# A change to a kernel

A Trainium2 kernel in raw Bass. Each change is traced through the code before it is run; then its result is given, and at the end why.

## The inputs

The reference program's inputs, by name, type and shape:

~~~text
x: float32 [6250, 256]
src: int32 [100000]
dst: int32 [100000]
edge_weight: float32 [100000]
L0_gnn_W0: float32 [256, 256]
L0_gnn_b0: float32 [256]
L0_gnn_g0: float32 [256]
L0_gnn_beta0: float32 [256]
L0_gnn_W1: float32 [256, 256]
L0_gnn_b1: float32 [256]
L0_gnn_g1: float32 [256]
L0_gnn_beta1: float32 [256]
L0_ffn_Wr: float32 [256, 8]
L0_ffn_br: float32 [8]
L0_ffn_ln_g: float32 [8, 256]
L0_ffn_ln_b: float32 [8, 256]
L0_ffn_W1: float32 [8, 256, 1024]
L0_ffn_b1: float32 [8, 1024]
L0_ffn_W2: float32 [8, 1024, 256]
L0_ffn_b2: float32 [8, 256]
L1_gnn_W_self: float32 [256, 256]
L1_gnn_b_self: float32 [256]
L1_gnn_W_msg: float32 [256, 256]
L1_gnn_b_msg: float32 [256]
L1_gnn_ln_gamma: float32 [256]
L1_gnn_ln_beta: float32 [256]
L1_ffn_attention_mask: float32 [8, 1, 1, 512]
L1_ffn_wr: float32 [256, 1]
L1_ffn_br: float32 [1]
L1_ffn_w1: float32 [256, 1024]
L1_ffn_b1: float32 [1024]
L1_ffn_w2: float32 [1024, 256]
L1_ffn_b2: float32 [256]
~~~

## The kernel

This version passes the check below. Parts that the changes do not touch are left out, as marked.

~~~python
from contextlib import ExitStack
import numpy as np
import concourse.bass as bass
from concourse import mybir
ALU = mybir.AluOpType
ACT = mybir.ActivationFunctionType
AX = mybir.AxisListType.X
F32 = mybir.dt.float32
BF16 = mybir.dt.bfloat16
F16 = mybir.dt.float16
U16 = mybir.dt.uint16
I32 = mybir.dt.int32
P = 128
N = 6250
D = 256
KB = D // P
H = 1024
HB = H // P
NT = -(-N // P)
LAST = N - (NT - 1) * P
E = 100000
EC = 784
EROWS = E // EC
ETAIL = E - EROWS * EC
EU = 7
GROUPS = 4
SU = GROUPS * EU
HALF, QUARTERS = 4, 4
CH = EC
PLAN = HALF * QUARTERS
PIECES = -(-(E // P + NT) // (2 * PLAN)) * 2 * PLAN
QW = CH
BLOCK = 112
BLOCKS = CH // BLOCK
SE = 7
FLYING = 7
SENT = 392
PLACED = EC - SENT
# ... lines 39 to 44 stand in the diff
EX = 8
TOP = 2
FT = 256
MOE_TILES = (TOP * N + EX * (FT - 1)) // FT
KEEP = N // 2 - 1
MOD_TILES = -(-KEEP // FT)
MOD_COLS = MOD_TILES * FT // P
EPS = 1e-5
ROUNDS, WAYS = 4, 15
U = 7
STEPS = NT // U
TWICE = 64 + NT
assert CH % SU == 0 and CH * P >= E and BLOCKS * BLOCK == CH and BLOCK < P and CH < 1 << 10
assert PLACED == MID and PLACED % U == 0
assert STEPS * U == NT and MOE_TILES % 2 == 0
class Chain:
    def __init__(self, eng, sem):
        self.eng, self.sem, self.n, self.base = eng, sem, 0, 0
    def done(self, ins):
        ins.then_inc(self.sem, 1)
        self.n += 1
# ... lines 66 to 71 left out
        self.start, self.per, self.base = self.n, per, i * per
    def leave(self, iterations):
        assert self.n - self.start == self.per, (self.n - self.start, self.per)
        self.n, self.base = self.start + iterations * self.per, 0
# ... lines 76 to 78 left out
def rows(dram, t, n=P):
    return dram[t * P:t * P + n, :]
def tiles(dram, a, b):
    return dram[a * P:b * P, :].rearrange("(t p) d -> p t d", p=P)
class Program:
    def __init__(self, nc, ctx):
        self.nc, self.ctx, self.names, self.stage = nc, ctx, 0, ""
    def sb(self, name, shape, dt=F32, ctx=None):
        return (ctx or self.ctx).enter_context(self.nc.sbuf_tensor(self.stage + name, shape, dt))
    def ps(self, name, shape, ctx):
        return ctx.enter_context(self.nc.psum_tensor(self.stage + name, shape, F32))
    def sem(self, name, ctx):
        return self.nc.alloc_semaphore(self.stage + name)
def sort_edges_and_normalize(p, io, dram):
    nc = p.nc
    with ExitStack() as ctx:
        key = [p.sb(f"key{k}", [P, EC], I32, ctx) for k in range(2)]
        weight = p.edge_weight[:, 0:EC]
        win_i = p.sb("win_i", [P, EC], I32, ctx)
        win = p.sb("win", [P, EC], F16, ctx)
        mask = p.sb("mask", [P, U, EC], F16, ctx)
        ones_row = p.plan[:, 0:MID // 2].bitcast(F16)
        pos = p.sb("pos", [P, EC], F32, ctx)
        pos_i = p.sb("pos_i", [P, EC], I32, ctx)
# ... lines 103 to 109 stand in the diff
        strip = p.sb("strip", [P, NT - 1 + TWICE], F16, ctx)
        chosen = p.sb("chosen", [TWICE, NT], F16, ctx)
        total = p.sb("total", [P, 4], F32, ctx)
        full, start = (total[:, k:k + 1] for k in range(1, 3))
        room = p.acc[:].rearrange("p t d -> p (t d)")
        fill = room[:, 0:2 * QW].bitcast(I32)
        zero = room[:, 2 * QW:2 * QW + 4 * D]
        wload = room[:, 2 * QW + 4 * D:2 * QW + 4 * D + 4 * KB * D].rearrange("p (k b d) -> p k b d", k=4, b=KB)
        xb = p.xb
        norm = RowNorm(p, ctx, p.norm_end)
        spare = p.sb("spare", [P, 2 * U + 1], F32, ctx)
        used = 2 * QW + 4 * D + 4 * KB * D
        hot = room[:, used:used + U * (CH + 3 * P) // 2].bitcast(F16).rearrange("p (b c) -> p b c", b=U)
        used += U * (CH + 3 * P) // 2
        base = room[:, used:used + EC // 2].bitcast(F16)
        used += EC // 2
        edge_col, edge_lane = (p.edge_weight[:, k * PLACED:(k + 1) * PLACED] for k in range(2))
        edge_high, edge_low = (p.edge_row[:, k * PLACED:(k + 1) * PLACED].bitcast(F32) for k in range(2))
        numbers = p.edge_local[:, 0:CH // 2].bitcast(F16)
# ... lines 129 to 134 left out
        s_dve, s_addr, s_fill, s_prefill = s("s_dve"), s("s_addr"), s("s_fill"), s("s_prefill")
        s_zero, s_xpad, s_x, s_xnout = s("s_zero"), s("s_xpad"), s("s_x"), s("s_xnout")
        scatter = Scatter(p, ctx, dram["table0"], addr[0], rec[0].unsqueeze(2))
# ... lines 138 to 148 left out
        runs = [(0, 0, SENT, bank, (0, 1, 2, 0, 1, 2, 3)), (0, SENT, EC, bank, (0, 1, 2, 0, 1, 2, 3)),
                (1, 0, EC, pair, (0, 1, 2, 0, 1, 2, 1))]
        AHEAD = 2
        @block.gpsimd
        def _(pool):
# ... lines 154 to 160 left out
            nc.gpsimd.affine_select(out=p.ident[:], in_=p.ident[:], compare_op=ALU.not_equal, fill=1.0, base=0,
                                    pattern=[[-1, P]], channel_multiplier=1).then_inc(s_const, 1)
            nc.gpsimd.affine_select(out=p.before[:], in_=p.before[:], compare_op=ALU.is_gt, fill=0.0, base=0,
                                    pattern=[[1, P]], channel_multiplier=-1).then_inc(s_const, 1)
            nc.gpsimd.affine_select(out=p.upto[:], in_=p.upto[:], compare_op=ALU.is_ge, fill=0.0, base=0,
# ... lines 166 to 172 left out
            pool.wait_ge(s_prefill, 32)
# ... lines 174 to 191 left out
                        nc.scalar.activation(hot[:, j, CH + part * P:CH + (part + 1) * P],
                                             hot[:, j, CH + 2 * P:CH + 3 * P], ACT.Copy,
                                             scale=value[:, bass.ds(n, 1)]).then_inc(s_scaled, 1)
            act.wait_ge(s_placed, U + PLACED + 2)
            nc.scalar.activation(p.edge_local[:, 0:CH].rearrange("p (b c) -> p b c", b=2),
                                 placed[0][:, :, 0:CH // 2], ACT.Copy, scale=float(LOW)).then_inc(s_whole, 1)
        @block.sync
        def _(sp):
            def load(out, source, sem):
                for a, b in ((0, EVEN), (EVEN, EROWS)):
                    sp.dma_start(out[a:b, :], source[a * EC:b * EC].rearrange("(p c) -> p c", c=EC)).then_inc(sem, 16)
                sp.dma_start(out[EROWS:EROWS + 1, 0:ETAIL],
                             source[EROWS * EC:E].rearrange("(a c) -> a c", a=1)).then_inc(sem, 16)
            sp.wait_ge(s_keyfill, 1)
            load(key[0], io["src"], s_keys0)
            sp.wait_ge(s_keyfill, 2)
            load(key[1], io["dst"], s_keys1)
            sp.wait_ge(s_keyfill, 3)
# ... lines 210 to 216 stand in the diff
            sp.wait_ge(s_zero, 1)
            zeros = 0
            for name in ("moe_in", "moe_out"):
                flat = dram[name].rearrange("(g r) d -> g (r d)", r=4)
                total = flat.shape[0]
                first = 0 if name.endswith("in") else total - P // 4
                for g in range(first, total, P):
                    n = min(P, total - g)
                    sp.dma_start(flat[g:g + n, :], zero[0:n, :]).then_inc(s_zero, 16)
                    zeros += 1
            send_steps(sp, norm.made(), dram["xn"], xb, s_xnout)
            sp.wait_ge(s_xnout, 16 * STEPS)
            small = 0
            with nc.allow_non_contiguous_dma("small parameters"):
                for dst, source in p.small:
                    sp.dma_start(dst, source).then_inc(s_small, 16)
                    small += 1
            sp.wait_ge(s_small, 16 * small)
            sp.wait_ge(s_zero, 1 + 16 * zeros)
        @block.tensor
        def _(pe):
# ... lines 238 to 273 left out
            for k in range(4):
                for kb in range(KB):
# ... lines 276 to 278 left out
                    for jb in range(KB):
                        last = nc.tensor.transpose(psw[n % 2][:, jb * P:(jb + 1) * P],
                                                   wload[:, k, jb, kb * P:(kb + 1) * P], p.ident[:])
                    last.then_inc(s_wT, 1)
# ... lines 283 to 300 left out
        def _(dve):
            c = Chain(dve, s_dve)
            M = TWICE
            def count(k):
# ... lines 305 to 315 left out
                nc.vector.tensor_copy(full[0:M, :], running[0:M, EC - 1:EC]).then_inc(s_full, 1)
# ... lines 317 to 356 left out
            def address(k, part):
                nc.vector.scalar_tensor_tensor(out=addr[k][:, part], in0=lane[:, part], scalar=float(QW),
# ... lines 359 to 368 left out
            nc.vector.memset(weight, 0.0).then_inc(s_keyfill, 1)
            nc.vector.memset(fill, NONE << KEYBITS).then_inc(s_fill, 1)
# ... lines 371 to 376 left out
            c.done(nc.vector.memset(chosen[:], 0.0))
            c.done(nc.vector.memset(before_twice, 0.0))
            c.settle()
            for k in (NT - 1, M - 1):
                c.done(nc.vector.memset(strip[:, k:k + 1], 1.0))
            for k in range(U):
                nc.vector.memset(spare[:, k:k + 1], 0.0).then_inc(s_counted, 1)
                nc.vector.memset(spare[:, U + k:U + k + 1], 0.0).then_inc(s_placed, 1)
            nc.vector.memset(spare[:, 2 * U:2 * U + 1], 0.0).then_inc(s_pos, 1)
            dve.wait_ge(s_const, 3)
            c.done(nc.vector.tensor_copy(before[:], p.before[:]))
            for a in (0, M - NT):
                c.done(nc.vector.tensor_copy(before_twice[:, a:a + NT], p.before[0:NT, 0:NT]))
            c.done(nc.vector.tensor_copy(chosen[0:NT, :], p.ident[0:NT, 0:NT]))
            c.done(nc.vector.tensor_scalar(chosen[M - NT:M, :], p.ident[M - NT:M, M - NT:M], float(LOW), None, ALU.mult))
            c.settle()
            nc.vector.memset(spare[:, 0:1], 0.0).then_inc(s_tools, 1)
            dve.wait_ge(s_keys0, 48)
# ... lines 395 to 401 stand in the diff
            places(part)
            address(0, part)
            rank(1)
            part = slice(SENT, EC)
            places(part)
            c.done(nc.vector.tensor_copy(edge_lane, lane[:, part]))
            c.done(nc.vector.tensor_copy(edge_col, win_i[:, part]))
            c.link(nc.vector.tensor_single_scalar(pos_i[:, part], rec[0][:, part], LOWBITS, ALU.arith_shift_right))
            c.done(nc.vector.tensor_single_scalar(lane[:, part], rec[0][:, part], LOW - 1, ALU.bitwise_and))
            c.done(nc.vector.tensor_scalar(edge_high, pos_i[:, part], -float(NONE << (KEYBITS - LOWBITS)), None, ALU.add))
            c.settle()
            c.link(nc.vector.tensor_copy(edge_low, lane[:, part]))
            tile_numbers(1)
            c.link(nc.vector.tensor_tensor(rec[1], local[:], key[0][:], ALU.bitwise_or))
            count(1)
            rank(2)
            places(slice(0, EC))
            address(1, slice(0, EC))
# ... lines 420 to 448 left out
class RowNorm:
    def __init__(self, p, ctx, room=None):
        self.p = p
        tag = f"n{p.names}"
        p.names += 1
        sizes = {"stats": [P, NT, 6], "mean": [P, NT], "half": [P, NT], "var": [P, NT], "rstd": [P, NT], "shift": [P, NT]}
        self.stats, self.mean, self.half, self.var, self.rstd, self.shift = room.rooms if room else (
            p.sb(tag + name, size, F32, ctx) for name, size in sizes.items())
        self.rooms = (self.stats, self.mean, self.half, self.var, self.rstd, self.shift)
        self.s_var = p.sem(tag + "s_var", ctx)
        self.s_std = p.sem(tag + "s_std", ctx)
        self.s_shift, self.s_by_dve, self.s_by_act = (p.sem(tag + x, ctx) for x in ("s_shift", "s_by_dve", "s_by_act"))
    def take(self, row, t):
        return self.p.nc.vector.bn_stats(self.stats[:, bass.ds(t, 1), :].rearrange("p a s -> p (a s)"), row)
# ... lines 463 to 509 left out
def send_steps(sp, made, dram, buf, sem):
    with sp.Fori(0, STEPS) as i:
        for counted, per in made:
            sp.wait_ge(counted, per * i + per)
        sp.dma_start(dram[bass.ds(P * U * i, P * U), :].rearrange("(t p) d -> p t d", p=P),
                     buf[:, bass.ds(U * i, U), 0:D]).then_inc(sem, 16)
class Binning:
    def __init__(self, p, ctx, bins, chunks):
        self.p, self.bins, self.chunks = p, bins, chunks
        tag = f"b{p.names}"
        p.names += 1
        self.count = p.sb(tag + "count", [P, bins], F32, ctx)
        self.start = p.sb(tag + "start", [P, bins], F32, ctx)
        self.total = p.sb(tag + "total", [P, 2 * bins + 2], F32, ctx)
        self.total_i = p.sb(tag + "total_i", [P, bins + 1], I32, ctx)
        self.full = p.sb(tag + "full", [P, bins + 1], F32, ctx)
        self.cum = p.sb(tag + "cum", [P, bins], F32, ctx)
        self.onesb = p.sb(tag + "onesb", [P, bins], F32, ctx)
        self.ended = p.sb(tag + "ended", [P, chunks], F32, ctx)
        self.ps = p.ps(tag + "ps", [P, 512], ctx)
        self.psrow = p.ps(tag + "psrow", [P, 1024], ctx)
        self.s_count = p.sem(tag + "s_count", ctx)
        self.s_sums = p.sem(tag + "s_sums", ctx)
        self.s_whole = p.sem(tag + "s_whole", ctx)
        self.s_cum = p.sem(tag + "s_cum", ctx)
        self.s_ended = p.sem(tag + "s_ended", ctx)
        self.s_row = p.sem(tag + "s_row", ctx)
    def products(self, pe, k, count, s_count):
        p, nc, B = self.p, self.p.nc, self.bins
# ... lines 539 to 546 left out
        for a in range(0, self.chunks, 512):
            n = min(512, self.chunks - a)
            last = nc.tensor.matmul(self.psrow[0:1, a:a + n], p.ones[0:B, 0:1], self.ended[0:B, a:a + n],
                                    start=True, stop=True)
        last.then_inc(self.s_row, 1)
    def starts(self, dve, c, k, shift, chunk):
        p, nc, B = self.p, self.p.nc, self.bins
# ... lines 554 to 570 left out
    def table(self, dve, c, k, row):
        p, nc, B, M = self.p, self.p.nc, self.bins, self.chunks
# ... lines 573 to 577 left out
        c.link(nc.vector.tensor_scalar(row[0:1, 0:M], self.psrow[0:1, 0:M], float(B - 1), None, ALU.min))
# ... lines 579 to 582 left out
def sum_over_edges(p, source, order, weighted, table, own=None, centre=()):
    nc, v = p.nc, p.nc.vector
    with ExitStack() as ctx:
        cols = D if weighted else D + 1
        fields = 2 if weighted else 1
        got = p.sb("got", [P, SU, cols], F32, ctx)
        onehot = p.sb("onehot", [P, QUARTERS * HALF, P], F32, ctx)
        spare = p.sb("spare", [P, 4], F32, ctx)
# ... lines 591 to 605 left out
        if own is not None:
            own_rhs, own_biases = own
            own_row, own_flip = p.sb("own_row", [P, 2, D], F32, ctx), p.sb("own_flip", [P, 2, D], F32, ctx)
            own_bias = p.rec1[0:1, 0:D // 2, :].rearrange("a c f -> a (c f)").bitcast(F32)
# ... lines 610 to 616 left out
        if table is not None:
# ... lines 618 to 623 left out
            raw = take(CH * fields).bitcast(I32).rearrange("p (q a) -> p q a", a=fields)
            dense = [take(CH) for k in range(fields)]
            dense_flip = [take(BLOCKS * P, BLOCK) for k in range(fields)]
# ... lines 627 to 632 left out
            local_i = spot[:, 0:CH].bitcast(I32)
            ended, counts, groups = (spot[0:NT, a:a + n] for a, n in
                                     ((CH, PIECES), (CH + PIECES, P), (CH + PIECES + P, CH // EU)))
            row_i = room[0:1, at:at + PIECES].bitcast(I32)
            at += PIECES
            cell, cell_i = p.sb("cell", [P, 5], F32, ctx), p.sb("cell_i", [P, 2], I32, ctx)
            s_raw, s_dve, s_table, s_dense, s_ended, s_started, s_tiles, s_turned, s_kept_flip, s_low, s_high = (
                s("u_" + x) for x in ("s_raw", "s_dve", "s_table", "s_dense", "s_ended", "s_started", "s_tiles", "s_turned",
                                      "s_kept_flip", "s_low", "s_high"))
            s_pick, s_picked, s_plan, s_placed, s_zeroed = (
                s("u_" + x) for x in ("s_pick", "s_picked", "s_plan", "s_placed", "s_zeroed"))
            early = 2 * fields * CH
            parts = [(0, 512), (512, PIECES)]
            count_row = banks[1][0:1, PIECES - 512:PIECES - 512 + CH // EU]
        block = ctx.enter_context(nc.Block())
        STEP = 2 * PLAN
        STEPE = PIECES // STEP
        PER = STEP // HALF
        assert STEPE > NT // 2
        def over_steps(eng, step):
            if own is None:
                with eng.Fori(0, STEPE) as i:
                    step(i, 0)
            else:
                with eng.Fori(0, NT // 2) as i:
                    step(i, 2)
                for i in range(NT // 2, STEPE):
                    step(i, NT % 2 if i == NT // 2 else 0)
# ... lines 661 to 667 stand in the diff
                    freed[:, bass.ds(GROUPS * i, GROUPS)], (mybir.EngineType.SP,), min_val=0, max_val=PIECES // HALF,
                    skip_runtime_bounds_check_because="the table counts groups of four pieces, from one up")
                for h in range(GROUPS):
                    if not (isinstance(i, int) and h < 2):
                        sp.wait_ge(s_sum, at_least_one(sp, used[h], PIECES // HALF))
                        sp.sem_inc(s_free, 1)
                    gate(sp, s_got[h], 16 * EU * i + 16 * EU, s_landed)
            step(0)
            with sp.Fori(1, CH // SU) as i:
                step(i)
        @block.scalar
        def _(act):
            if table is not None:
                for k in range(fields):
                    act.wait_ge(s_turned, k + 1)
                    for a, n, bank in ((0, 512, 6), (512, BLOCKS * P - 512, 7)):
                        nc.scalar.activation(dense_flip[k][:, a:a + n], banks[bank][0:BLOCK, 0:n],
                                             ACT.Copy).then_inc(s_kept_flip, 1)
# ... lines 686 to 720 left out
        def _(pool):
            if not weighted:
                pool.wait_ge(s_ready, 1)
            if table is not None:
# ... lines 725 to 733 left out
        def _(pe):
            if table is not None:
# ... lines 736 to 739 left out
                def turn(k):
                    for b in range(BLOCKS):
                        last = nc.tensor.transpose(banks[6 + b // 4][0:BLOCK, b % 4 * P:(b % 4 + 1) * P],
                                                   dense[k][:, b * BLOCK:(b + 1) * BLOCK], p.ident[:])
                    last.then_inc(s_turned, 1)
                pe.wait_ge(s_dense, fields)
                turn(0)
                pe.wait_ge(s_started, 2)
                for half, (a, b) in enumerate(parts):
                    last = nc.tensor.matmul(banks[4 + half][:, 0:b - a], counts, ended[:, a:b], start=True, stop=True)
                last.then_inc(s_low, 1)
# ... lines 751 to 755 left out
                for k in range(fields):
# ... lines 757 to 759 left out
                for b in range(BLOCKS):
                    first, end = BLOCK * b, BLOCK * b + reach[b]
                    for k in range(fields):
                        for half, (a, z) in enumerate(parts):
                            lo, hi = max(first, a), min(end, z)
                            if lo < hi:
                                last = nc.tensor.matmul(banks[2 * k + half][:, lo - a:hi - a], dense_flip[k][:, b * P:(b + 1) * P],
                                                        pick[b][:, lo - first:hi - first], start=False,
                                                        stop=(b == BLOCKS - 1 or (half == 0 and end >= z)))
                last.then_inc(s_picked, 1)
                for half, (a, b) in enumerate(parts):
                    last = nc.tensor.matmul(banks[6 + half][:, 0:b - a], counts, started[:, a:b], start=True, stop=True)
                last.then_inc(s_high, 1)
                pe.wait_ge(s_plan, 3)
            pe.wait_ge(s_ready, 1)
            def step(i, owns):
                for k in range(PER):
# ... lines 777 to 787 left out
                    for j in range(HALF):
# ... lines 789 to 792 left out
                        if n % (STEP // 2) == 3 and q < owns:
                            mm.then_inc(s_sum, 1)
                            pe.wait_ge(s_put, 2 * i + q + 1)
                            for kb in range(KB):
                                last = nc.tensor.transpose(ps_flip[q][:, kb * P:(kb + 1) * P],
                                                           own_row[:, q, kb * P:(kb + 1) * P], p.ident[:])
                            last.then_inc(s_flip, 1)
# ... lines 800 to 810 left out
        def _(dve):
            def unpack(c):
                dve.wait_ge(s_raw, 16)
                whole = p.edge_local[:, 0:CH]
                if not weighted:
                    c.link(v.tensor_tensor(whole, whole, raw[:, :, 0], ALU.add))
                    c.link(v.tensor_copy(raw[:, :, 0], whole))
                v.tensor_single_scalar(p.edge_row[:], raw[:, :, 0], (1 << KEYBITS) - 1, ALU.bitwise_and).then_inc(s_table, 1)
                c.link(v.tensor_single_scalar(local_i, raw[:, :, 0], KEYBITS, ALU.arith_shift_right))
                v.tensor_copy(dense[0], local_i).then_inc(s_dense, 1)
                if weighted:
                    v.tensor_copy(dense[1], raw[:, :, 1].bitcast(F32)).then_inc(s_dense, 1)
# ... lines 823 to 857 left out
            def plans(c):
# ... lines 859 to 867 left out
                last = numbers.rearrange("a (g q j) -> a g q j", q=QUARTERS, j=HALF)[:, :, :, HALF - 1]
                quarter = row_i[:, 0:PIECES // HALF].rearrange("a (g q) -> a g q", q=QUARTERS)
                c.link(v.tensor_scalar(quarter, last, 9363.0, None, ALU.mult))
# ... lines 871 to 888 left out
            def build(k, c, built):
# ... lines 890 to 893 left out
                if weighted:
                    ins.then_inc(s_built, 1)
                    dve.wait_ge(s_built, built)
                    weight = p.edge_weight[:, bass.ds(c, HALF)].unsqueeze(2).to_broadcast([P, HALF, P])
                    ins = v.tensor_tensor(out, out, weight, ALU.mult)
# ... lines 899 to 903 left out
            if table is not None:
# ... lines 905 to 911 left out
            v.memset(spare[:, 0:2], 0.0).then_inc(s_added[HALF - 1], 1)
            if table is None:
                v.memset(p.acc[:], 0.0).then_inc(s_added[HALF - 1], 1)
            else:
                v.memset(spare[:, 2:4], 0.0).then_inc(s_added[HALF - 1], 1)
                dve.wait_ge(s_zeroed, 3)
            with dve.Fori(0, PIECES // PLAN) as g:
                _, tile_regs = nc.values_load_multi_w_load_instructions(
                    p.tile_of[0][0:1, bass.ds(PLAN * g, PLAN)], (mybir.EngineType.DVE,),
                    min_val=0, max_val=NT - 1,
                    skip_runtime_bounds_check_because="the table counts the tiles that ended, and is cut at NT - 1")
# ... lines 923 to 933 left out
BANK = [0, 1, 2, 0, 1, 2, 3]
class Project:
    def __init__(self, p, ctx, rhs, cols, put, take, then):
        self.p, self.rhs, self.cols, self.put, self.take, self.then = p, rhs, cols, put, take, then
        n = len(rhs)
        self.slots = p.sb("pr_rows", [P, U, n, D], F32, ctx)
        self.flip = p.sb("pr_flip", [P, U, n * D], F32, ctx)
        self.spare = p.sb("pr_spare", [P, 6], F32, ctx)
        self.ps_flip = [p.ps(f"pr_psflip{i}", [P, 512], ctx) for i in range(4)]
        self.ps_out = [p.ps(f"pr_psout{i}", [P, 512], ctx) for i in range(4)]
        self.s_put, self.s_flip, self.s_copied, self.s_out, self.s_taken = (
            p.sem(f"pr_{x}", ctx) for x in ("s_put", "s_flip", "s_copied", "s_out", "s_taken"))
# ... lines 946 to 954 left out
    def dve(self, dve, c):
# ... lines 956 to 960 left out
        for k in range(3):
            p.nc.vector.memset(self.spare[:, k:k + 1], 0.0).then_inc(self.s_taken, 1)
# ... lines 963 to 980 left out
    def pe(self, pe):
        nc, n = self.p.nc, len(self.rhs)
        def flip(t, u):
            pe.wait_ge(self.s_put, n * t + n)
            pe.wait_ge(self.s_copied, t + 1)
            for k in range(n):
                for kb in range(KB):
                    last = nc.tensor.transpose(self.ps_flip[BANK[u]][:, (k * KB + kb) * P:(k * KB + kb + 1) * P],
                                               self.slots[:, u, k, kb * P:(kb + 1) * P], self.p.ident[:])
            last.then_inc(self.s_flip, 1)
        for t in range(self.FLIP):
            flip(t, t)
        def tile(t, u, more):
# ... lines 994 to 996 left out
            pe.wait_ge(self.s_taken, t + 1)
            for k in range(n):
                for kb in range(KB):
                    last = nc.tensor.matmul(self.ps_out[BANK[u]][:, 0:self.cols],
                                            self.flip[:, u, (k * KB + kb) * P:(k * KB + kb + 1) * P],
                                            self.rhs[k][kb], start=(k + kb == 0), stop=(k == n - 1 and kb == KB - 1))
            last.then_inc(self.s_out, 1)
        self.steps(pe, tile)
    def act(self, act):
        nc, n = self.p.nc, len(self.rhs)
        for k in range(3):
            nc.scalar.activation(self.spare[:, 3 + k:4 + k], self.p.eps[:], ACT.Copy).then_inc(self.s_copied, 1)
        def tile(t, u, more):
            act.wait_ge(self.s_flip, t + 1)
            nc.scalar.activation(self.flip[:, u, :], self.ps_flip[BANK[u]][:, 0:n * D], ACT.Copy).then_inc(self.s_copied, 1)
        self.steps(act, tile)
def last_index(pool, value):
    register = pool.alloc_register()
# ... lines 1015 to 1023 stand in the diff
            h = (c - first) // SE % FLYING
            if (c - first) % SE == 0 and sent[h]:
# ... lines 1026 to 1038 stand in the diff
    nc, v = p.nc, p.nc.vector
    with ExitStack() as ctx:
        deg, std = p.sb("g_deg", [P, NT], F32, ctx), p.sb("g_std", [P, NT], F32, ctx)
        norm2 = left or RowNorm(p, ctx)
        flip, scaled = p.sb("g_flip", [P, U, D], F32, ctx), p.sb("g_scaled", [P, U, D], F32, ctx)
        assert D == 16 * 16
        squares = p.sb("g_squares", [P, 2, D], F32, ctx)
        mixed = p.sb("g_mixed", [P, U, D], F32, ctx) if mean_of_edges else None
        if residual is not None:
            active, old = p.sb("g_active", [P, U, D], F32, ctx), p.sb("g_old", [P, U, D], F32, ctx)
        ps_flip = [p.ps(f"g_psflip{i}", [P, 512], ctx) for i in range(BANKS)]
        ps_out = [p.ps(f"g_psout{i}", [P, 512], ctx) for i in range(BANKS)]
        s = lambda name: p.sem("g_" + name, ctx)
        s_dve, s_put, s_flip, s_copied, s_out, s_square = (
            s(x) for x in ("s_dve", "s_put", "s_flip", "s_copied", "s_out", "s_square"))
        s_taken, s_std, s_rstd, s_scaled, s_active, s_summed, s_copy = (
            s(x) for x in ("s_taken", "s_std", "s_rstd", "s_scaled", "s_active", "s_summed", "s_copy"))
        s_old = [s(f"s_old{u}") for u in range(U)]
        if scatters is not None:
# ... lines 1058 to 1064 left out
        def _(pe):
            def turn(t):
# ... lines 1067 to 1071 left out
                for kb in range(KB):
                    last = nc.tensor.transpose(ps_flip[t % BANKS][:, kb * P:(kb + 1) * P], rows_in[:, kb * P:(kb + 1) * P],
                                               p.ident[:])
                last.then_inc(s_flip, 1)
            for t in range(FLIPS):
                turn(t)
            for t in range(NT):
# ... lines 1079 to 1085 left out
                for kb in range(KB):
                    last = nc.tensor.matmul(out, flip[:, t % U, kb * P:(kb + 1) * P], p.wT[:, wk, kb, :], start=False,
                                            stop=(kb == KB - 1))
                last.then_inc(s_out, 1)
        @block.scalar
        def _(act):
# ... lines 1092 to 1121 left out
            if residual is not None:
                norm2.root(act)
                if left is None:
# ... lines 1125 to 1128 left out
        def _(dve):
# ... lines 1130 to 1166 left out
            if residual is not None:
# ... lines 1168 to 1170 left out
                norm2.finish(dve, c, shift=left is not None and shift)
                if left is None:
# ... lines 1173 to 1190 left out
def route_to_experts(p):
    nc, v = p.nc, p.nc.vector
    with ExitStack() as outer:
        logits = p.sb("r_logits", [P, NT, EX], F32, outer)
        with ExitStack() as ctx:
# ... lines 1196 to 1206 left out
            def _(pe):
                def turn(t):
                    if t >= 4:
                        pe.wait_ge(s_copied, t - 3)
                    for kb in range(KB):
                        last = nc.tensor.transpose(ps_flip[t % 4][:, kb * P:(kb + 1) * P], p.acc[:, t, kb * P:(kb + 1) * P],
                                                   p.ident[:])
                    last.then_inc(s_flip, 1)
# ... lines 1215 to 1217 left out
                for kb in range(KB):
                    last = nc.tensor.matmul(ps_out[3][:, 0:P], p.ones[:], columns_in[:, kb, :], start=(kb == 0),
                                            stop=(kb == KB - 1))
                last.then_inc(s_total, 1)
                for t in range(NT):
# ... lines 1223 to 1229 left out
                    for kb in range(KB):
                        last = nc.tensor.matmul(ps_out[t % 4][:, 0:P], flip[:, t % U, kb * P:(kb + 1) * P],
                                                columns_in[:, kb, :], start=(kb == 0), stop=(kb == KB - 1))
                    last.then_inc(s_out, 1)
# ... lines 1234 to 1242 left out
            def _(dve):
# ... lines 1244 to 1247 left out
                wide = lambda ap: ap.unsqueeze(2).to_broadcast([P, NT, EX])
# ... lines 1249 to 1256 left out
                v.tensor_tensor(base[:], wide(norm.shift[:]), across(ps_out[3][:, 0:EX]), ALU.mult).then_inc(s_base, 1)
# ... lines 1258 to 1267 left out
        with ExitStack() as ctx:
# ... lines 1269 to 1278 left out
            def wide(ap):
# ... lines 1280 to 1288 left out
            def _(dve):
# ... lines 1290 to 1300 left out
                for k, hot in enumerate((hot0, hot1)):
                    c.link(v.tensor_reduce(top[k][:], values[:], AX, ALU.max))
                    c.link(v.tensor_tensor(tmp[:], values[:], wide(top[k][:]), ALU.is_equal))
                    c.link(v.tensor_tensor(tmp[:], tmp[:], expert[:], ALU.mult))
                    c.link(v.tensor_reduce(first[:], tmp[:], AX, ALU.min))
                    c.link(v.tensor_tensor(hot[:], expert[:], wide(first[:]), ALU.is_equal))
# ... lines 1307 to 1312 left out
                for hot in (hot0, hot1):
                    c.done(v.tensor_tensor(hot[:], hot[:], wide(valid[:]), ALU.mult))
# ... lines 1315 to 1327 left out
                b.table(dve, c, 0, p.tile_plan[:, :, 0])
# ... lines 1329 to 1335 left out
def dispatch(p, into, places, choices):
    nc = p.nc
    with ExitStack() as ctx:
# ... lines 1339 to 1348 left out
        def _(pool):
            limit = last_index(pool, places - 1)
            for t in range(NT):
# ... lines 1352 to 1356 left out
                for k in range(choices):
                    pool.indirect_dma_start(into[0:places, :], bass.IndirectOffsetOnAxis(ap=p.place_i[:, k, t:t + 1], axis=0),
                                            p.xb[:, t, :], None, bounds_check=limit,
# ... lines 1360 to 1410 left out
def ffn(p, source, result, count, weights, experts, func, scatters):
    nc, v = p.nc, p.nc.vector
    W1, W2, b1, b2 = weights
    with ExitStack() as ctx:
        wslots = 2 if experts else 1
        size = wslots * KB * H
        if experts:
            room = p.xb[:].rearrange("p t d -> p (t d)")
        else:
            room = p.sb("f_weights", [P, 2 * size], F32, ctx)
        w1 = room[:, 0:size].rearrange("p (s b h) -> p s b h", s=wslots, b=KB)
        w2 = room[:, size:2 * size].rearrange("p (s b d) -> p s b d", s=wslots, b=HB)
# ... lines 1423 to 1452 left out
        def _(sp):
# ... lines 1454 to 1490 left out
            def tile(t, k, uses, left):
                if left > 4:
# ... lines 1493 to 1495 left out
                if experts and left > 2:
                    plans = plan(t + 2, 2 if left > 3 else 1)
                    if left > 3:
# ... lines 1499 to 1511 left out
        def _(pe):
            def flip(t, k, uses):
                pe.wait_ge(s_x[k], 16 * uses + 16)
                for blk in range(2):
                    for kb in range(KB):
                        last = nc.tensor.transpose(ps_x[k][:, kb, blk * P:(blk + 1) * P],
                                                   xin[:, k, blk, kb * P:(kb + 1) * P], p.ident[:])
                last.then_inc(s_flip, 1)
# ... lines 1520 to 1550 left out
            def tile(t, k, uses, left):
                if left > 2:
                    flip(t + 2, k, uses + 1)
                for j in range(0, HB, 2):
                    if left > 1:
# ... lines 1556 to 1561 left out
        def _(act):
            def tile(t, k, uses, left):
# ... lines 1564 to 1572 left out
        def _(dve):
# ... lines 1574 to 1587 left out
            def tile(t, k, uses, left):
                if left > 2:
# ... lines 1590 to 1603 left out
def modulate_half(p, pair, out, wr, weights):
    nc, v = p.nc, p.nc.vector
    with ExitStack() as outer:
        weight = p.share[:, 0, :]
        W1, W2, b1, b2 = weights
        w1, w2 = p.sb("f_w1", [P, KB, H], F32, outer), p.sb("f_w2", [P, HB, D], F32, outer)
        token, home, share = p.place_i[:, 0, 0:MOD_COLS], p.place_i[:, 1, 0:MOD_COLS], p.share[:, 1, 0:MOD_COLS]
        s_weights, s_base, s_kept = (p.sem("h_" + n, outer) for n in ("s_weights", "s_base", "s_kept"))
        with ExitStack() as ctx:
# ... lines 1613 to 1620 left out
            def _(dve):
                for t in range(NT):
# ... lines 1623 to 1625 left out
                    v.scalar_tensor_tensor(out=junk[:], in0=p.xb[:, t, :], scalar=1.0, in1=wr, op0=ALU.mult, op1=ALU.mult,
                                           accum_out=weight[:, t:t + 1]).then_inc(s_dots, 1)
                dve.wait_ge(s_dots, NT)
                v.tensor_scalar(weight, weight, p.mod_br[:, 0:1], None, ALU.add).then_inc(s_dots, 1)
# ... lines 1630 to 1643 left out
                    sp.wait_ge(norm.s_by_act, U * i + U)
                    sp.dma_start(x_dram[:, t, :], p.xb[:, t, :]).then_inc(s_kept, 16)
                    sp.wait_ge(s_base, i + 1)
                    sp.dma_start(base_dram[:, t, :], p.acc[:, t, 0:D]).then_inc(s_kept, 16)
                    if i < STEPS - 1:
                        sp.dma_start(tiles(out, U * i, U * i + U), p.acc[:, t, 0:D]).then_inc(s_kept, 16)
                sp.dma_start(tiles(out, U * (STEPS - 1), NT - 1), p.acc[:, U * (STEPS - 1):NT - 1, 0:D]).then_inc(s_kept, 16)
                sp.dma_start(rows(out, NT - 1, LAST), p.acc[0:LAST, NT - 1, 0:D]).then_inc(s_kept, 16)
        with ExitStack() as ctx:
            bits, sign, part = (p.sb("h_" + n, [P, NT], I32, ctx) for n in ("bits", "sign", "part"))
            high, low, hit, above, tie, ties, sel, ones, past, scan, carry = (
                p.sb("h_" + n, [P, NT], F32, ctx)
                for n in ("high", "low", "hit", "above", "tie", "ties", "sel", "ones", "past", "scan", "carry"))
            cell = p.sb("h_cell", [P, 12], F32, ctx)
            many = p.sb("h_many", [P, WAYS, NT], F32, ctx)
            nums, enough, steps_up = (p.sb("h_" + n, [P, WAYS], F32, ctx)
                                              for n in ("nums", "enough", "steps_up"))
            ps_n = p.ps("h_ps_n", [P, 512], ctx)
            s_dve, s_n, s_sum, s_hot, s_found = (p.sem("h2_" + n, ctx) for n in ("s_dve", "s_n", "s_sum", "s_hot", "s_found"))
            pad, found = p.sb("h_pad", [P, MOD_COLS], F32, ctx), p.sb("h_found", [P, 5, MOD_COLS], F32, ctx)
            five = p.sb("h_five", [P, NT, 5], BF16, ctx)
            lane_hot, column_hot = p.sb("h_lane_hot", [P, NT, P], BF16, ctx), p.sb("h_column_hot", [P, NT, MOD_COLS], BF16, ctx)
            size, spare = U * 5 * MOD_COLS, p.rec1[:].rearrange("p c f -> p (c f)").bitcast(BF16)
            old = p.wT[:].rearrange("p w b d -> p (w b d)").bitcast(BF16)
            carried = [(old[:, size * i:size * i + size] if i < 4 else spare[:, size * (i - 4):size * (i - 3)]).rearrange(
                "p (t f c) -> p t f c", t=U, f=5) for i in range(STEPS)]
            ps_found = p.ps("h_ps_found", [P, 512], ctx)
            block = ctx.enter_context(nc.Block())
            at, num, goal, over, start = (cell[:, k:k + 1] for k in range(5))
            @block.tensor
            def _(pe):
                for r in range(2):
                    for n in range(ROUNDS):
                        pe.wait_ge(s_n, (ROUNDS + 1) * r + n + 1)
                        nc.tensor.matmul(ps_n[:, 0:WAYS], p.ones[:], nums[:], start=True, stop=True).then_inc(s_sum, 1)
                    pe.wait_ge(s_n, (ROUNDS + 1) * (r + 1))
                    nc.tensor.matmul(ps_n[:, 0:1], p.ones[:], num, start=True, stop=True).then_inc(s_sum, 1)
                pe.wait_ge(s_n, 2 * ROUNDS + 3)
                nc.tensor.matmul(ps_n[:, 64:64 + NT], p.before[:], tie[:], start=True, stop=True)
                nc.tensor.matmul(ps_n[:, 128:128 + NT], p.ones[:], tie[:], start=True, stop=True).then_inc(s_sum, 1)
                pe.wait_ge(s_n, 2 * ROUNDS + 4)
                nc.tensor.matmul(ps_n[:, 0:1], p.before[:], num, start=True, stop=True).then_inc(s_sum, 1)
                for t in range(NT):
                    if t % U == 0:
                        pe.wait_ge(s_hot, t // U + 1)
                    mm = nc.tensor.matmul(ps_found[:, 0:5 * MOD_COLS], lane_hot[:, t, :],
# ... lines 1690 to 1697 left out
            def _(dve):
                c = Chain(dve, s_dve)
                wi = weight.bitcast(I32)
# ... lines 1701 to 1712 left out
                c.done(v.tensor_scalar(pad[:], p.iota[:, 0:MOD_COLS], float(P), p.part_no[:, 0:1], ALU.mult, ALU.add))
                c.done(v.tensor_scalar(carry[:], p.node_no[:], p.part_no[:, 0:1], 1.0 / P, ALU.subtract, ALU.mult))
                c.done(v.tensor_copy(five[:, :, 2], weight))
# ... lines 1716 to 1719 left out
                c.done(v.tensor_tensor(ties[:], weight, five[:, :, 2], ALU.subtract))
# ... lines 1721 to 1776 left out
                for i in range(STEPS):
                    t = slice(U * i, U * i + U)
                    c.done(v.tensor_tensor(column_hot[:, t, :], p.iota[:, 0:MOD_COLS].unsqueeze(1).to_broadcast([P, U, MOD_COLS]),
                                           high[:, t].unsqueeze(2).to_broadcast([P, U, MOD_COLS]), ALU.is_equal))
# ... lines 1781 to 1783 left out
                    v.tensor_tensor(carried[i], column_hot[:, t, :].unsqueeze(2).to_broadcast([P, U, 5, MOD_COLS]),
                                    five[:, t, :].unsqueeze(3).to_broadcast([P, U, 5, MOD_COLS]), ALU.mult).then_inc(s_hot, 1)
                dve.wait_ge(s_found, 1)
                c.link(v.tensor_copy(found[:].rearrange("p f c -> p (f c)"), ps_found[:, 0:5 * MOD_COLS]))
# ... lines 1788 to 1796 left out
        with ExitStack() as ctx:
# ... lines 1798 to 1814 left out
            def _(pool):
                limit = last_index(pool, N - 1)
# ... lines 1817 to 1821 left out
                for t in range(MOD_TILES):
                    pool.wait_ge(s_done, 2 * t + 2)
                    for blk in range(2):
                        pool.indirect_dma_start(out, bass.IndirectOffsetOnAxis(ap=home[:, 2 * t + blk:2 * t + blk + 1], axis=0),
                                                held(t)[:, blk, 1, :], None, bounds_check=limit,
# ... lines 1827 to 1829 left out
            def _(pe):
                def flip(t):
                    pe.wait_ge(s_x[t], 32)
                    for blk in range(2):
                        for kb in range(KB):
                            last = nc.tensor.transpose(ps_x[t % 2][:, kb, blk * P:(blk + 1) * P],
                                                       held(t)[:, blk, 0, kb * P:(kb + 1) * P], p.ident[:])
                    last.then_inc(s_flip, 1)
# ... lines 1838 to 1888 left out
                enter(0)
                enter(1)
                for t in range(MOD_TILES):
                    if t + 2 < MOD_TILES:
                        enter(t + 2)
                    dve.wait_ge(s_down, t + 1)
                    for blk in range(2):
                        v.tensor_tensor(y[:, t % 2, blk, :], ps_y[t % 2][:, blk, :], b2, ALU.add).then_inc(s_y, 1)
                    for blk in range(2):
                        base = held(t)[:, blk, 1, :]
                        dve.wait_ge(s_y, 2 * t + blk + 1)
                        v.scalar_tensor_tensor(out=base, in0=y[:, t % 2, blk, :], scalar=share[:, 2 * t + blk:2 * t + blk + 1],
                                               in1=base, op0=ALU.mult, op1=ALU.add).then_inc(s_done, 1)
INS = ["x", "src", "dst", "edge_weight", "L0_gnn_W0", "L0_gnn_b0", "L0_gnn_g0", "L0_gnn_beta0", "L0_gnn_W1",
       "L0_gnn_b1", "L0_gnn_g1", "L0_gnn_beta1", "L0_ffn_Wr", "L0_ffn_br", "L0_ffn_ln_g", "L0_ffn_ln_b",
       "L0_ffn_W1", "L0_ffn_b1", "L0_ffn_W2", "L0_ffn_b2", "L1_gnn_W_self", "L1_gnn_b_self", "L1_gnn_W_msg",
       "L1_gnn_b_msg", "L1_gnn_ln_gamma", "L1_gnn_ln_beta", "L1_ffn_wr", "L1_ffn_br", "L1_ffn_w1", "L1_ffn_b1",
       "L1_ffn_w2", "L1_ffn_b2"]
def columns(ap):
# ... lines 1908 to 1914 stand in the diff
    with ExitStack() as ctx:
        p = Program(nc, ctx)
        p.ident, p.before, p.upto, p.ones, p.iota = (p.sb(n, [P, P]) for n in ("ident", "before", "upto", "ones", "iota"))
        p.chunk_no, p.part_no, p.node_no = p.sb("chunk_no", [P, PIECES]), p.sb("part_no", [P, 1]), p.sb("node_no", [P, NT])
        p.eps = p.sb("eps", [P, 1])
# ... lines 1920 to 1926 stand in the diff
        p.ln_g, p.ln_b = p.sb("ln_g", [P, KB, EX]), p.sb("ln_b", [P, KB, EX])
        p.moe_b1, p.moe_b2, p.mod_b1 = p.sb("moe_b1", [P, EX, HB]), p.sb("moe_b2", [P, EX, D]), p.sb("mod_b1", [P, HB])
        row_params = {name: p.sb("row_" + name, [P, D]) for name in
                      ("L0_gnn_b0", "L0_gnn_b1", "L1_gnn_b_self", "L1_gnn_b_msg", "L0_gnn_g0", "L0_gnn_g1",
                       "L1_gnn_ln_gamma", "L0_gnn_beta0", "L0_gnn_beta1", "L1_gnn_ln_beta", "L1_ffn_b2", "L1_ffn_wr")}
        p.tile_of = [p.sb("tile_of", [1, PIECES], I32)]
        p.plan, p.bounds = p.sb("plan", [P, PIECES // PLAN * (PLAN + QUARTERS) + CH // EU], I32), p.sb("bounds", [P, 2, 2])
        p.tile_plan = p.tile_of[0][0:1, 0:2 * MOE_TILES].rearrange("a (t v) -> a t v", v=2)
        p.norm_in, p.norm_out, p.norm_end = RowNorm(p, ctx), RowNorm(p, ctx), RowNorm(p, ctx)
        p.table1 = dram["table1"]
        p.small = [(p.Wr[:], io["L0_ffn_Wr"].rearrange("(b p) e -> p b e", p=P)),
                   (p.br[:], io["L0_ffn_br"].partition_broadcast(P)),
                   (p.mod_br[:], io["L1_ffn_br"].partition_broadcast(P)),
                   (p.mod_b1[:], columns(io["L1_ffn_b1"]))]
        for e in range(EX):
            p.small += [(p.ln_g[:, :, e], columns(io["L0_ffn_ln_g"][e, :])),
                        (p.ln_b[:, :, e], columns(io["L0_ffn_ln_b"][e, :])),
                        (p.moe_b1[:, e, :], columns(io["L0_ffn_b1"][e, :])),
                        (p.moe_b2[:, e, :], io["L0_ffn_b2"][e, :].partition_broadcast(P))]
        for name, row in row_params.items():
            source = io[name].rearrange("d a -> (d a)") if name == "L1_ffn_wr" else io[name]
            p.small.append((row[:], source.partition_broadcast(P)))
# ... lines 1949 to 1952 left out
        stage("sort", sort_edges_and_normalize, io, dram)
        centre = [p.wT[:, k, kb, :] for k in range(4) for kb in range(KB)]
        centre += [row_params[name][:] for name in ("L0_gnn_b0", "L0_gnn_b1", "L1_gnn_b_self", "L1_gnn_b_msg")]
        stage("sum0", sum_over_edges, dram["xn"], 0, False, dram["table0"], None, centre)
        stage("gnn0", gnn_dense, 0, True, row_params["L0_gnn_b0"], row_params["L0_gnn_g0"],
              row_params["L0_gnn_beta0"], ACT.Silu, None, dram["h1"], (0, FEW))
        stage("sum1", sum_over_edges, dram["h1"], 0, False, None)
# ... lines 1960 to 1963 left out
        stage("moe_in", dispatch, dram["moe_in"], MOE_TILES * FT, TOP)
        stage("moe", ffn, dram["moe_in"], dram["moe_out"], MOE_TILES,
              (io["L0_ffn_W1"], io["L0_ffn_W2"], p.moe_b1, p.moe_b2), True, ACT.Gelu, (MOST, EC))
        stage("moe_out", combine, dram["moe_out"], TOP, p.share, p.norm_out, dram["x2"], dram["xn"])
        stage("sum2", sum_over_edges, dram["xn"], 1, True, dram["table1"],
              ([p.wT[:, 2, kb, :] for kb in range(KB)], [row_params["L1_gnn_b_self"], row_params["L1_gnn_b_msg"]]))
        stage("gnn2", gnn_dense, 3, False, None,
              row_params["L1_gnn_ln_gamma"], row_params["L1_gnn_ln_beta"], ACT.Gelu, dram["x2"], None, None, p.norm_end)
        stage("half", modulate_half, dram["pair"], out, row_params["L1_ffn_wr"][:],
# ... lines 1973 to 1986 left out
~~~

## The check

Each version is built for the chip and then run in the instruction-level simulator with its race detector on. The run must end, and the outputs must be finite and agree with the reference within bounds. A version can fail by a data race, a semaphore race, a deadlock, NaN or inf, wrong values, a read of memory that it has not written, or a refusal by the build. The simulator fills memory that was never written with NaN and refuses most reads of bytes that still belong to an earlier tile.

## Change 1, to the kernel above

~~~diff
--- before.py
+++ after.py
@@ -39,6 +39,7 @@
 MID = EC // 2
 EVEN = EROWS // 16 * 16
 KEYBITS = 13
+WIDE = 128
 NONE = P
 LOWBITS = 9
 LOW = 1 << LOWBITS
@@ -103,7 +104,7 @@
         lane = p.sb("lane", [P, EC], I32, ctx)
         local = p.sb("local_sh", [P, EC], I32, ctx)
         addr = [p.sb("addr0", [P, EC], I32, ctx), p.addr1]
-        rec = [p.sb("rec0", [P, EC], I32, ctx)[:], p.rec1[:, :, 0]]
+        rec = [p.sb("rec0", [P, EC], I32, ctx)[:], p.rec1[:, 0:EC, 0]]
         running, base_i = pos_i[:].bitcast(F32), lane
         before = p.sb("before16", [P, P], F16, ctx)
         before_twice = p.plan[0:NT, MID // 2:MID // 2 + TWICE].bitcast(F32)
@@ -210,7 +211,9 @@
             load(weight, io["edge_weight"], s_keys1)
             sp.wait_ge(s_fill, 1)
             sp.dma_start(dram["table0"].rearrange("(p q) a -> p (q a)", p=P), fill[:, 0:QW]).then_inc(s_prefill, 16)
-            sp.dma_start(dram["table1"].rearrange("(p q) a -> p (q a)", p=P), fill[:, :]).then_inc(s_prefill, 16)
+            left = P * QW - E
+            sp.dma_start(dram["table1"][E:, 0:2].rearrange("(p r) a -> p r a", r=4),
+                         fill[0:left // 4, 0:8].rearrange("p (r a) -> p r a", a=2)).then_inc(s_prefill, 16)
             sp.wait_ge(s_xpad, 1)
             sp.dma_start(xb[:, 0:NT - 1, :], tiles(io["x"], 0, NT - 1)).then_inc(s_x, 16)
             sp.dma_start(xb[0:LAST, NT - 1, :], rows(io["x"], NT - 1, LAST)).then_inc(s_x, 16)
@@ -395,7 +398,8 @@
             tile_numbers(0)
             count(0)
             dve.wait_ge(s_keys1, 96)
-            c.done(nc.vector.tensor_copy(p.rec1[:].bitcast(F32)[:, :, 1], weight))
+            c.done(nc.vector.tensor_copy(p.rec1[:].bitcast(F32)[:, 0:EC, 1], weight))
+            c.done(nc.vector.memset(p.rec1[:, EC:, :], 0))
             c.link(nc.vector.tensor_tensor(rec[0], local[:], key[1][:], ALU.bitwise_or))
             rank(0)
             part = slice(0, SENT)
@@ -661,7 +665,7 @@
         @block.sync
         def _(sp):
             if table is not None:
-                sp.dma_start(raw, table.rearrange("(p q) a -> p q a", p=P)).then_inc(s_raw, 16)
+                sp.dma_start(raw, table.rearrange("(p q) a -> p q a", p=P)[:, :, 0:fields]).then_inc(s_raw, 16)
                 sp.wait_ge(s_plan, 3)
             def step(i):
                 _, used = nc.values_load_multi_w_load_instructions(
@@ -1015,9 +1019,12 @@
     pool.reg_mov(register, value)
     return register
 class Scatter:
-    def __init__(self, p, ctx, table, addr, rec):
+    def __init__(self, p, ctx, table, addr, rec, taken=1):
+        self.taken = taken
         self.p, self.table, self.addr, self.rec = p, table, addr, rec
         self.s_sent = [p.sem(f"sc_s_sent{h}", ctx) for h in range(FLYING)]
+    def row(self, c):
+        return self.rec[:, c:c + self.taken, :].rearrange("p c f -> p (c f)")
     def run(self, pool, first, end):
         sent, limit = [0] * FLYING, last_index(pool, P * QW - 1)
         for c in range(first, end):
@@ -1026,13 +1033,13 @@
                 pool.wait_ge(self.s_sent[h], sent[h])
             sent[h] += 16
             pool.indirect_dma_start(self.table, bass.IndirectOffsetOnAxis(ap=self.addr[:, c:c + 1], axis=0),
-                                    self.rec[:, c, :], None, bounds_check=limit,
+                                    self.row(c), None, bounds_check=limit,
                                     oob_is_err=False).then_inc(self.s_sent[h], 16)
         for h in range(FLYING):
             pool.wait_ge(self.s_sent[h], sent[h])
 FEW, MOST = 72, 168
 def second_scatter(p, ctx):
-    return Scatter(p, ctx, p.table1, p.addr1, p.rec1)
+    return Scatter(p, ctx, p.table1, p.addr1, p.rec1, WIDE // 2)
 BANKS, FLIPS, PUTS = 4, 2, 4
 SCALE_LAG, ACTIVE_LAG, SUM_LAG = 9, 10, 12
 def gnn_dense(p, wk, mean_of_edges, row_bias, gamma, beta, func, residual, copy, scatters, left=None, shift=True):
@@ -1908,7 +1915,7 @@
     return ap.rearrange("(b p) -> p b", p=P)
 def build(nc, io, out):
     dram = {name: nc.dram_tensor(name, shape, dt).ap() for name, shape, dt in (
-        ("table0", (P * QW, 1), I32), ("table1", (P * QW, 2), I32), ("xn", (NT * P, D), F32),
+        ("table0", (P * QW, 1), I32), ("table1", (P * QW, WIDE), I32), ("xn", (NT * P, D), F32),
         ("h1", (NT * P, D), F32), ("x2", (NT * P, D), F32),
         ("moe_in", (MOE_TILES * FT, D), F32), ("moe_out", (MOE_TILES * FT + P, D), F32),
         ("pair", (NT * P, 2 * D), F32))}
@@ -1920,7 +1927,7 @@
         p.acc, p.xb = p.sb("acc", [P, NT, D + 1]), p.sb("xb", [P, NT, D])
         p.edge_row = p.sb("edge_row", [P, CH], I32)
         p.edge_local, p.edge_weight = (p.sb(n, [P, PIECES + PLAN]) for n in ("edge_local", "edge_weight"))
-        p.addr1, p.rec1 = p.sb("addr1", [P, EC], I32), p.sb("rec1", [P, EC, 2], I32)
+        p.addr1, p.rec1 = p.sb("addr1", [P, EC], I32), p.sb("rec1", [P, EC + (WIDE - 2) // 2, 2], I32)
         p.place_i, p.share = p.sb("place_i", [P, TOP, NT], I32), p.sb("share", [P, TOP, NT])
         p.wT, p.Wr = p.sb("wT", [P, 4, KB, D]), p.sb("Wr", [P, KB, EX])
         p.br, p.mod_br = p.sb("br", [P, EX]), p.sb("mod_br", [P, 1])
~~~

### Trace

1. The hunks, in the diff's order.
 - a) Adds `WIDE = 128`.
 - b) `rec[1]` becomes `p.rec1[:, 0:EC, 0]`.
 - c) The `table1` prefill changes from the whole table to `[E:, 0:2]`, taken from `fill[0:left // 4, 0:8]`.
 - d) The weight copy goes to columns 0:EC of `rec1`, and a memset of `p.rec1[:, EC:, :]` is added.
 - e) The `raw` load takes `[:, :, 0:fields]`.
 - f) `Scatter` gains `taken` and `row(c)`; `second_scatter` passes `WIDE // 2` = 64.
 - g) DRAM `table1` becomes (P * QW, 128).
 - h) SBUF `rec1` becomes [128, 784 + 63, 2].

2. Shape of the scatter source. `self.rec[:, c:c + self.taken, :]` flattens to 64 * 2 = 128 int32, one `table1` row of 512 bytes.
 - At c = 0 it covers columns 0 to 63, and at c = 392 columns 392 to 455.
 - At c = 783 it covers 783 to 846, and `rec1` has 847 columns, so the last trip ends exactly on the tensor's end.
 - For table0, `rec[0].unsqueeze(2)` with `taken=1` gives [P, 1], as before. The field pair of edge c lies in words 0 and 1 of its row. The source is contiguous inside a partition.

3. Are all source bytes written? Columns 0:784 of field 1 come from the weight copy. Field 0 comes from the `bitwise_or` into `rec[1]`. Columns 784:847 come from the new memset. The memset touches bytes disjoint from the copy before it and from the `c.link` instruction after it. The second scatter runs in later stages (`(0, FEW)` in gnn0, `(MOST, EC)` in moe), so the 63 columns ahead of c are finished by then. The reach beyond column c is closed.

4. Do wide rows collide? Each destination row is 128 words and the indirect offset is on axis 0 of a (100352, 128) table, so distinct addresses give disjoint 512-byte rows. The Trainium skill warns that repeated indices in one DMA keep only one writer; the width does not alter the addresses. Seven semaphores still rotate and each waits for its own count. No new race appears.

5. Space and reuse. `rec1` grows by 63 * 8 = 504 bytes per partition; the total cannot be formed from the printed lines. `carried` uses 3 * 7 * 5 * 26 = 2730 bf16 elements of `rec1`, well inside it. `own_bias` uses columns 0:128 in sum2, after the scatter has ended. DRAM holds 100352 * 512, about 51 MB.

6. The load in sum2. `table.rearrange("(p q) a -> p q a", p=P)[:, :, 0:fields]` reads words 0:2 of every one of the 784 rows per partition. The innermost run is contiguous. About 100352 / 16 = 6272 descriptors fall to each engine, below the 65,535 that the Trainium skill's DMA page gives. The junk words 2:128 are never read. For table0, `0:1` is the full width.

7. Prefill shapes. `left` = 128 * 784 - 100000 = 352, so the destination is [88, 4, 2] and the source is `fill[0:88, 0:8]` viewed as [88, 4, 2]. They match. It is one DMA with 16 increments, so `pool.wait_ge(s_prefill, 32)` still holds back the first scatter. Semaphores are unchanged.

8. Who now writes the other rows? Before, every row held `NONE << KEYBITS` first. Now only rows 100000 to 100351 do, and the rest depend on the scatter. There are 100000 edges and 100352 rows, so the question is whether the 352 rows that no edge takes are those at the end of the address range.

9. Address layout. The line is `out=addr[k][:, part], in0=lane[:, part], scalar=float(QW)`, so address = lane * 784 + column, with `edge_col` from `win_i` and `edge_lane` from `lane`. The load puts that row at partition lane, column q. Each column is one chunk of 128 consecutive sorted edges: `PIECES` is built on `E // P + NT`, chunks plus one split per tile, and a column's one-hot product goes into a node tile. Position i therefore appears to be lane i % 128, column i // 128. The body of `places` is left out.

10. By hand. Position 0 goes to row 0, position 1 to row 784, and position 50000 to lane 80, column 390, row 63110. The last edge, 99999, is column 781, lane 31, row 25085. The free cells are column 781 for lanes 32 to 127 (96) and columns 782 and 783 for all lanes (256): 352 in all. Their rows are 782, 783, 1566, 1567 and so on up to 100351. The prefill covers lane 127, columns 432 to 783. Only 3 of the 352 free cells lie there.

11. Could the padding slots fill those cells? Input slots 432 to 783 of lane 127 have fill keys, whose value is in left-out lines. If they were ranked after all edges they would take the free cells and no prefill would matter. The printed lines point the other way: histogram and strip serve `NT` bins with no bin for padding, the scatter uses `oob_is_err=False` with `limit` P * QW - 1, and the earlier code prefilled table1 although all EC columns are scattered. This suggests padding is dropped out of bounds. Padding ranked inside tile 48 stays possible.

12. Consequence if dropped. Row 782 has no writer, so the load of `raw[0, 782, :]` reads memory that was never written, which the simulator fills with NaN. The local part as an integer is finite after the shift and matches no lane. The weight, read by `v.tensor_copy(dense[1], raw[:, :, 1].bitcast(F32))`, would be NaN if that load passed.

13. Weighing. Widths, bounds, source initialisation and semaphore counts close. What stays open is the reduced prefill, aimed at contiguous tail addresses while the free cells run down the last columns of every lane. If padding is dropped, this is met on every schedule. The hidden key fill leaves a real chance of a pass. The forecast is NaN.

Verdict before the run: it produces NaN or inf (chance of passing: 42 in 100).

### Result

The version was refused by the build.

~~~text
AssertionError: ran out of SBUF while allocating tensor sort_strip (dt.float16[128, 161]); need 322B, have 288B (base=229056, top=229344)
  line 1960, in build: stage("sort", sort_edges_and_normalize, io, dram)
  line 1959, in stage: make(p, *args)
  line 111, in sort_edges_and_normalize: strip = p.sb("strip", [P, NT - 1 + TWICE], F16, ctx)
  line 88, in sb: return (ctx or self.ctx).enter_context(self.nc.sbuf_tensor(self.stage + name, shape, dt))
~~~

## Trying a fix

The allocator needs 322 bytes per partition for `strip` ((48 + 113) * 2) and has 288 between base 229056 and top 229344. `rec1` grew from 784 to 847 columns of 8 bytes, 504 bytes more, so 792 were left before; step 5 names the growth without the total. `chosen`, `total` and `spare` follow and need 98, 16 and 60 bytes, so 34 bytes are not enough. This repair is to supply the scatter's overrun without new space. `addr1` is wholly written in the sort and only read by the scatter, so it can lie directly behind the 784 record columns and serve as the junk. The added memset can then go. Separately, steps 8 to 10 show the reduced prefill missing most free cells; filling both fields of every row mends that too.

~~~diff
--- before.py
+++ after.py
@@ -212,7 +212,6 @@
             sp.wait_ge(s_fill, 1)
             sp.dma_start(dram["table0"].rearrange("(p q) a -> p (q a)", p=P), fill[:, 0:QW]).then_inc(s_prefill, 16)
-            left = P * QW - E
-            sp.dma_start(dram["table1"][E:, 0:2].rearrange("(p r) a -> p r a", r=4),
-                         fill[0:left // 4, 0:8].rearrange("p (r a) -> p r a", a=2)).then_inc(s_prefill, 16)
+            sp.dma_start(dram["table1"].rearrange("(p q) a -> p q a", p=P)[:, :, 0:2],
+                         fill[:, :].rearrange("p (q a) -> p q a", a=2)).then_inc(s_prefill, 16)
             sp.wait_ge(s_xpad, 1)
             sp.dma_start(xb[:, 0:NT - 1, :], tiles(io["x"], 0, NT - 1)).then_inc(s_x, 16)
@@ -400,5 +399,4 @@
             dve.wait_ge(s_keys1, 96)
             c.done(nc.vector.tensor_copy(p.rec1[:].bitcast(F32)[:, 0:EC, 1], weight))
-            c.done(nc.vector.memset(p.rec1[:, EC:, :], 0))
             c.link(nc.vector.tensor_tensor(rec[0], local[:], key[1][:], ALU.bitwise_or))
             rank(0)
@@ -1928,5 +1926,6 @@
         p.edge_row = p.sb("edge_row", [P, CH], I32)
         p.edge_local, p.edge_weight = (p.sb(n, [P, PIECES + PLAN]) for n in ("edge_local", "edge_weight"))
-        p.addr1, p.rec1 = p.sb("addr1", [P, EC], I32), p.sb("rec1", [P, EC + (WIDE - 2) // 2, 2], I32)
+        p.rec1 = p.sb("rec1", [P, EC + EC // 2, 2], I32)
+        p.addr1 = p.rec1[:, EC:EC + EC // 2, :].rearrange("p c f -> p (c f)")
         p.place_i, p.share = p.sb("place_i", [P, TOP, NT], I32), p.sb("share", [P, TOP, NT])
         p.wT, p.Wr = p.sb("wT", [P, 4, KB, D]), p.sb("Wr", [P, KB, EX])
~~~

The joint tensor takes 1176 * 8 = 9408 bytes, exactly the former 6272 + 3136, so the sort fits as before. The last source ends at column 846, inside 1176, over addresses already written. The prefill keeps one DMA and its count, with 6272 rows per engine. Risks are a left-out use of `p.addr1` that needs a tensor rather than a view, a left-out reuse of it between scatters, or a fault in the wide rows not yet seen. Chance of passing: 77 in 100.

The patched version passed the check.

The run confirms that the space is enough and that a view serves as `addr1`; no run was on a chip. The patch cures the fault, keeps the 512-byte rows and gives up the reduced prefill. No run tested that hunk alone, and what it mends rests on the left-out `places`. The 34 bytes in the cause are the shortfall of `strip` alone. All four tensors need 496 bytes before rounding, at least 208 more than were left. The 792 bytes given as left before the change do not allow for rounding of the grown tensor, which the printed lines do not show.

## Why change 1 failed

A tensor opened in `build` keeps its bytes on every partition through all stages, so the sort stage must fit into what such tensors leave. The rule, need against space left, comes from the message. Before the change the slack left by the narrower `rec1` protected `strip` and the tensors after it.

On a chip. The build refuses this version, so no program exists and nothing reaches a chip.

The trace in hindsight. Step 5 went wrong: "`rec1` grows by 63 * 8 = 504 bytes per partition; the total cannot be formed from the printed lines". The growth is right. The second half gave up too early, for a close lower bound can be formed. With PIECES = 832 the printed persistent tensors sum to 170864 bytes and the printed sort tensors up to `before16` to 41024, together 211888.

The 16 KiB descriptor scratch in the Trainium skill's SBUF page brings this to 228272 of 229376. That leaves at most 1104 bytes for rounding, any allocation in left-out lines, and the 496 bytes from `strip` to `spare`. Many small tensors, such as the `[P, NT]` ones, are open to rounding, so a pass on space was in doubt.

Step 13 then closed "Widths, bounds" and did not weigh space at all.

The prefill suspicion of steps 8 to 12 was a second matter, masked by the refusal and never run. The arithmetic of step 10 recounts correctly for the layout that it infers. The patched version fills words 0 and 1 of every row, so it passes whether or not padding slots take the free cells, and its pass does not settle that question. By step 10's layout, columns 781 to 783 of every lane would have been enough.

To carry over. When a change widens a tensor that lives for the whole kernel, even by about 500 bytes per partition, add up the allocations open in the fullest stage, with the scratch and rounding. Small growth is no reason to skip the sum when the large buffers already fill SBUF.
